# A change to a kernel

A Trainium2 kernel in Tile for eight cores. Each change is traced through the code before it is run; then its result is given, and at the end why.

## The inputs

From the reference program:

~~~python
kernel_name = 'mk_xattn_ffn_d1_seqx_r8_b61e9e'
~~~

The reference program's inputs, by name, type and shape, before any split over the cores:

~~~text
x: bfloat16 [64, 128, 128]
ctx_1024: bfloat16 [64, 120, 128]
L0_xattn_wq: bfloat16 [128, 128]
L0_xattn_bq: bfloat16 [128]
L0_xattn_wk: bfloat16 [128, 128]
L0_xattn_bk: bfloat16 [128]
L0_xattn_wv: bfloat16 [128, 128]
L0_xattn_bv: bfloat16 [128]
L0_xattn_wo: bfloat16 [128, 128]
L0_xattn_bo: bfloat16 [128]
L0_ffn_gate_w: bfloat16 [8, 128]
L0_ffn_expert_bias: bfloat16 [8]
L0_ffn_w1: bfloat16 [8, 128, 352]
L0_ffn_w2: bfloat16 [8, 352, 128]
L0_ffn_w3: bfloat16 [8, 128, 352]
~~~

## The kernel

This version passes the check below.

~~~python
import concourse.bass as bass
import concourse.tile as tile
from concourse import mybir
from concourse.masks import make_identity
F32 = mybir.dt.float32
BF16 = mybir.dt.bfloat16
I32 = mybir.dt.int32
U32 = mybir.dt.uint32
ALU = mybir.AluOpType
ACTF = mybir.ActivationFunctionType
AX = mybir.AxisListType
_AXES = ("core_a", "core_b", "hbm")
def input_shard_spec():
    return {"x": (_AXES, None, None), "ctx_1024": (_AXES, None, None)}
def kernel(tc, ins, outs):
    nc = tc.nc
    S, K, D, H, E, HID = 128, 120, 128, 16, 8, 352
    G = 4
    HP = 384
    W = 258
    out = outs[0]
    with (
        tc.sbuf_pool(name="const", bufs=1) as const,
        tc.sbuf_pool(name="work", bufs=8) as work,
        tc.sbuf_pool(name="probs", bufs=16) as probs,
        tc.psum_pool(name="ps_s", bufs=2) as ps_s,
        tc.psum_pool(name="ps", bufs=3) as ps,
        tc.psum_pool(name="ps_o", bufs=1) as ps_o,
        tc.sbuf_pool(name="moe", bufs=8) as moe,
    ):
        xv = ins["x"].rearrange("(g b) s d -> g (b s) d", g=G).rearrange("g (p i) d -> p g i d", i=2)
        cv = ins["ctx_1024"].rearrange("(g b) s d -> g (b s) d", g=G).rearrange("g (p i) d -> p g i d", i=2)
        xt = const.tile([S, G, 2, D], BF16, name="xt")
        ct = const.tile([K, G, 2, D], BF16, name="ct")
        wraw = const.tile([D, 4, D], BF16, name="wraw")
        brows = const.tile([1, 4, D], BF16, name="brows")
        gw = const.tile([E, D], BF16, name="gw")
        ebias = const.tile([128, E], F32, name="ebias")
        eb8 = const.tile([E, E], BF16, name="eb8")
        ebc = const.tile([E, 1], BF16, name="ebc")
        w1 = const.tile([D, E, HP], BF16, name="w1")
        w3 = const.tile([D, E, HP], BF16, name="w3")
        w2 = const.tile([128, E, 3, D], BF16, name="w2")
        nc.sync.dma_start(out=xt[:, 0], in_=xv[:, 0])
        nc.scalar.dma_start(out=ct[:, 0], in_=cv[:, 0])
        nc.sync.dma_start(out=wraw[:, 0, :], in_=ins["L0_xattn_wq"][:, :])
        nc.scalar.dma_start(out=wraw[:, 1, :], in_=ins["L0_xattn_wk"][:, :])
        nc.sync.dma_start(out=brows[:, 0, :], in_=ins["L0_xattn_bq"][:].unsqueeze(0))
        nc.scalar.dma_start(out=brows[:, 1, :], in_=ins["L0_xattn_bk"][:].unsqueeze(0))
        nc.sync.dma_start(out=eb8[:], in_=ins["L0_ffn_expert_bias"][:].partition_broadcast(E))
        nc.sync.dma_start(out=ebc[:], in_=ins["L0_ffn_expert_bias"][:].unsqueeze(1))
        nc.sync.dma_start(out=wraw[:, 2, :], in_=ins["L0_xattn_wv"][:, :])
        nc.sync.dma_start(out=xt[:, 1:4], in_=xv[:, 1:4])
        nc.sync.dma_start(out=ct[:, 1:4], in_=cv[:, 1:4])
        nc.sync.dma_start(out=wraw[:, 3, :], in_=ins["L0_xattn_wo"][:, :])
        nc.sync.dma_start(out=brows[:, 2, :], in_=ins["L0_xattn_bv"][:].unsqueeze(0))
        nc.sync.dma_start(out=brows[:, 3, :], in_=ins["L0_xattn_bo"][:].unsqueeze(0))
        nc.sync.dma_start(out=gw[:], in_=ins["L0_ffn_gate_w"][:, :])
        nhalf = const.tile([128, 8], F32, name="nhalf")
        ones1 = const.tile([1, 128], BF16, name="ones1")
        ones = const.tile([128, 128], BF16, name="ones")
        warm = const.tile([128, 2, 128], BF16, name="warm")
        ident = const.tile([128, 128], BF16, name="ident")
        mask4 = const.tile([128, 4], F32, name="mask4")
        va = [const.tile([K, 2, H, 9], BF16, name=f"va{g}") for g in range(G)]
        permT = const.tile([E, E], BF16, name="permT")
        order_i = const.tile([1, E], I32, name="order_i")
        ebb = const.tile([E, 128], BF16, name="ebb")
        lt = const.tile([E, E], F32, name="lt")
        ecol = const.tile([E, 1], F32, name="ecol")
        ecb = const.tile([E, 1], BF16, name="ecb")
        place = const.tile([E, E], F32, name="place")
        own = const.tile([E, 1], F32, name="own")
        gt = const.tile([E, E], F32, name="gt")
        eq = const.tile([E, E], F32, name="eq")
        rank = const.tile([E, 1], F32, name="rank")
        wT = [const.tile([D, D], BF16, name=f"wT{i}") for i in range(4)]
        bias_f = const.tile([D, 2], F32, name="bias_f")
        gT = const.tile([D, E], BF16, name="gT")
        xtb = const.tile([S, 2 * G, D], F32, name="xtb")
        bb = const.tile([S, D], F32, name="bb")
        brow = const.tile([1, D], BF16, name="brow")
        bvb = const.tile([D, 1], BF16, name="bvb")
        xh = [const.tile([S, 2, D], BF16, name=f"xh{g}") for g in range(G)]
        qm = [const.tile([D, 4, 2, S], BF16, name=f"qm{g}") for g in range(G)]
        kT = [const.tile([D, 2, K], BF16, name=f"kT{g}") for g in range(G)]
        x1 = [const.tile([S, 2, D], F32, name=f"x1_{g}") for g in range(G)]
        x2 = [const.tile([S, 2, D], BF16, name=f"x2_{g}") for g in range(G)]
        x2T = [const.tile([D, 2, S], BF16, name=f"x2T_{g}") for g in range(G)]
        tri = const.tile([128, 128], BF16, name="tri")
        io8 = const.tile([128, E], F32, name="io8")
        io256 = const.tile([128, 256], BF16, name="io256")
        xs_b = [const.tile([D, W], BF16, name=f"xs{c}") for c in range(8)]
        hT_b = [const.tile([128, 3, W], BF16, name=f"hT{c}") for c in range(8)]
        pos = [const.tile([S, 4, 2], F32, name=f"pos{h}") for h in range(2)]
        sel_s = [const.tile([S, 4, 2], F32, name=f"sel{h}") for h in range(2)]
        wid = [const.tile([1, 4, 8], I32, name=f"wid{h}") for h in range(2)]
        res = [const.tile([S, 2, D], BF16, name=f"res{g}") for g in range(G)]
        every = [const.tile([S, 8, 2 * D], BF16, name=f"every{g}") for g in range(G)]
        ov = out.rearrange("(r g b) s d -> r g (b s) d", r=8, g=G).rearrange("r g (p i) d -> p g r (i d)", i=2)
        sc = 1.0 / (8.0 ** 0.5)
        steps = {}
        def step(key, eng, cost, rank_, after, fn, *args, take=None, give=(), ready=0.0):
            assert key not in steps, key
            steps[key] = dict(
                key=key, eng=eng, cost=cost, rank=rank_, after=list(after), run=lambda: fn(*args),
                take=take, give=give, ready=ready,
            )
        def dve(key, cost, rank_, after, name, *args, ready=0.0, take=None, give=(), **kw):
            step(key, "DVE", cost, rank_, after, lambda: getattr(nc.vector, name)(*args, **kw), ready=ready, take=take, give=give)
        nc.scalar.preload_act_table(ACTF.Exp)
        nc.vector.memset(nhalf[:], -0.5)
        nc.vector.memset(ones1[:], 1.0)
        nc.vector.memset(ones[:], 1.0)
        nc.vector.memset(warm[:], 0.0)
        for g in range(G):
            nc.vector.memset(va[g][:, :, :, 8:9], 1.0)
        make_identity(nc, ident[:])
        dve("mask4", 0.2, 11.7, [], "tensor_reduce",
            mask4[:], ident[:].rearrange("p (g j d) -> p j g d", g=4, j=4), axis=AX.XY, op=ALU.add, ready=11.6)
        def late_constants():
            kw = dict(channel_multiplier=0, allow_small_or_imprecise_dtypes=True)
            nc.gpsimd.memset(lt[:], 1.0)
            nc.gpsimd.affine_select(
                out=lt[:], in_=lt[:], compare_op=ALU.is_gt, fill=0.0, base=0, pattern=[[-1, E]], channel_multiplier=1
            )
            nc.gpsimd.iota(ecol[:], pattern=[[0, 1]], base=0, channel_multiplier=1, allow_small_or_imprecise_dtypes=True)
            nc.gpsimd.iota(place[:, 0:4], pattern=[[-2, 4]], base=6, **kw)
            nc.gpsimd.iota(place[:, 4:8], pattern=[[2, 4]], base=1, **kw)
        def later_constants():
            kw = dict(channel_multiplier=0, allow_small_or_imprecise_dtypes=True)
            nc.gpsimd.memset(tri[:], 1.0)
            nc.gpsimd.affine_select(
                out=tri[:], in_=tri[:], compare_op=ALU.is_gt, fill=0.0, base=0, pattern=[[1, 128]], channel_multiplier=-1
            )
            nc.gpsimd.iota(io8[:], pattern=[[1, E]], base=0, **kw)
            nc.gpsimd.iota(io256[:], pattern=[[1, 256]], base=0, **kw)
        def pads(i):
            if i < 2:
                nc.gpsimd.memset((w1, w3)[i][:, :, HID:HP], 0.0)
            elif i == 2:
                nc.gpsimd.memset(w2[96:128, :, 2, :], 0.0)
            else:
                for c in range(8):
                    nc.gpsimd.memset(xs_b[c][:, 0 : W : W - 1], 0.0)
                    nc.gpsimd.memset(hT_b[c][:, :, 0 : W : W - 1], 0.0)
        step("consts1", "POOL", 0.55, 13.2, [], late_constants)
        step("consts2", "POOL", 0.8, 26.0, [], later_constants)
        for i in range(4):
            step(("pads", i), "POOL", (0.25, 0.25, 0.9, 0.5)[i], 27.0 + i, [], pads, i)
        def expert_order():
            nc.vector.tensor_copy(ecb[:], ecol[:])
            nc.vector.tensor_copy(own[:], ebc[:])
            nc.vector.tensor_scalar(gt[:], eb8[:], own[:], None, ALU.is_gt)
            nc.vector.scalar_tensor_tensor(eq[:], eb8[:], own[:], lt[:], ALU.is_equal, ALU.mult)
            nc.vector.tensor_copy(ebb[:], ebc[:].to_broadcast([E, 128]))
        def expert_rank():
            nc.vector.tensor_tensor(gt[:], gt[:], eq[:], ALU.add)
            nc.vector.tensor_reduce(rank[:], gt[:], axis=AX.X, op=ALU.add)
            nc.vector.tensor_scalar(permT[:], place[:], rank[:], None, ALU.is_equal)
        X = {}
        def order_mm():
            X["orp"] = ps.tile([1, E], F32, name="orp", tag="p")
            nc.tensor.matmul(X["orp"][:], ecb[:], permT[:], start=True, stop=True)
        def expert_loads():
            for p in (3, 4, 2, 5, 1, 6, 0, 7):
                e = nc.sync.value_load(order_i[0:1, p : p + 1], min_val=0, max_val=E - 1)
                one = bass.ds(e, 1)
                nc.sync.dma_start(out=w1[:, p : p + 1, 0:HID], in_=ins["L0_ffn_w1"][one].rearrange("e d h -> d e h"))
                nc.sync.dma_start(out=w3[:, p : p + 1, 0:HID], in_=ins["L0_ffn_w3"][one].rearrange("e d h -> d e h"))
                w2e = ins["L0_ffn_w2"][one]
                nc.sync.dma_start(
                    out=w2[:, p, 0:2, :], in_=w2e[:, 0:256, :].rearrange("e (t h) d -> h (e t) d", t=2)
                )
                nc.sync.dma_start(out=w2[:96, p : p + 1, 2, :], in_=w2e[:, 256:HID, :].rearrange("e h d -> h e d"))
        step("eord", "DVE", 0.65, 17.65, ["consts1"], expert_order, ready=13.5)
        step("erank", "DVE", 0.45, 18.5, ["eord"], expert_rank)
        step("orp", "PE", 0.1, 18.9, ["erank"], order_mm, take="p")
        step("order", "DVE", 0.07, 19.0, ["orp"], lambda: nc.vector.tensor_copy(order_i[:], X["orp"][:]), give=["orp"])
        step("eload", "SP", 0.1, 19.1, ["order"], expert_loads)
        def weight_pe(i):
            X["wtp", i] = ps.tile([D, D], BF16, name="wtp", tag="p")
            nc.tensor.transpose(X["wtp", i][:], wraw[:, i, :], ident[:])
        def weight(i, t, eng, ready):
            copy = nc.scalar.copy if eng == "ACT" else nc.vector.tensor_copy
            step(("wtp", i), "PE", 0.11, t, [], weight_pe, i, take="p", ready=ready)
            step(("wT", i), eng, 0.15, t + 0.3, [("wtp", i)], lambda: copy(wT[i][:], X["wtp", i][:]), give=[("wtp", i)])
        def bias_pe():
            X["bp"] = ps.tile([D, 2], F32, name="bp", tag="p")
            for i in range(2):
                nc.tensor.matmul(X["bp"][:, i : i + 1], brows[:, i, :], ones1[:, 0:1], start=True, stop=True)
        weight(1, 12.4, "ACT", 12.1)
        step("bp", "PE", 0.1, 12.5, [], bias_pe, take="p", ready=12.7)
        step("bias", "DVE", 0.07, 12.7, ["bp"], lambda: nc.vector.tensor_copy(bias_f[:], X["bp"][:]), give=["bp"])
        weight(0, 12.45, "DVE", 12.1)
        weight(2, 14.0, "ACT", 14.1)
        weight(3, 19.5, "ACT", 16.0)
        def gate_pe():
            X["gtp"] = ps.tile([D, 2, E], F32, name="gtp", tag="p")
            nc.tensor.matmul(X["gtp"][:, 0, :], gw[:], permT[:], start=True, stop=True)
            nc.tensor.matmul(X["gtp"][:, 1, :], ebb[:], permT[:], start=True, stop=True)
        def gate_dve():
            nc.vector.tensor_copy(gT[:], X["gtp"][:, 0, :])
            nc.vector.tensor_copy(ebias[:], X["gtp"][:, 1, :])
        def bv_pe():
            X["bvp"] = ps.tile([D, 1], F32, name="bvp", tag="p")
            nc.tensor.matmul(X["bvp"][:], brows[:, 2, :], ones1[:, 0:1], start=True, stop=True)
        def br_pe():
            X["brp"] = ps.tile([1, D], F32, name="brp", tag="p")
            nc.tensor.matmul(X["brp"][:], bvb[:], wT[3][:], start=True, stop=True)
        def bb_pe():
            X["bbp"] = ps.tile([S, D], F32, name="bbp", tag="p")
            nc.tensor.matmul(X["bbp"][:], ones1[:], brow[:], start=True, stop=True)
        def residual(g):
            xf = xt[:].rearrange("p g i d -> p (g i) d")
            nc.gpsimd.tensor_tensor(
                xtb[:, 2 * g : 2 * g + 2], xf[:, 2 * g : 2 * g + 2], bb[:].unsqueeze(1).to_broadcast([S, 2, D]), ALU.add
            )
        step("bvp", "PE", 0.11, 20.0, [], bv_pe, take="p", ready=16.5)
        step("bvb", "DVE", 0.07, 20.25, ["bvp"], lambda: nc.vector.tensor_copy(bvb[:], X["bvp"][:]), give=["bvp"])
        step("brp", "PE", 0.2, 20.6, ["bvb", ("wT", 3)], br_pe, take="p")
        step("brow", "DVE", 0.2, 20.8, ["brp"],
             lambda: nc.vector.tensor_tensor(brow[:], X["brp"][:], brows[:, 3, :], ALU.add), give=["brp"], ready=17.0)
        step("bbp", "PE", 0.11, 21.2, ["brow"], bb_pe, take="p")
        step("bb", "DVE", 0.2, 21.3, ["bbp"], lambda: nc.vector.tensor_copy(bb[:], X["bbp"][:]), give=["bbp"])
        step("gtp", "PE", 0.1, 23.0, ["erank"], gate_pe, take="p", ready=17.5)
        step("gate_w", "DVE", 0.14, 24.7, ["gtp"], gate_dve, give=["gtp"])
        for g in range(G):
            step(("xtb", g), "POOL", 0.62, (22.0, 24.5, 28.5, 31.5)[g], ["bb"], residual, g, ready=14.6)
        def norm_stats(key, src):
            st = X["st", key] = work.tile([128, 2, 6], F32, name="st")
            for i in range(2):
                nc.vector.bn_stats(st[:, i, :], src[:, i, :])
        def norm_aggr(key):
            mv = X["mv", key] = work.tile([128, 2, 2], F32, name="mv")
            for i in range(2):
                nc.vector.bn_aggr(mv[:, i, :], X["st", key][:, i, :])
        def norm_eps(key):
            rs = X["rs", key] = work.tile([128, 2], F32, name="rs")
            nc.vector.tensor_scalar(rs[:], X["mv", key][:, :, 1], 1e-5, None, ALU.add)
        def norm_pow(key):
            rs = X["rs", key]
            nc.gpsimd.tensor_tensor(rs[:], rs[:], nhalf[:, 0:2], ALU.pow)
        def norm_apply(key, src, dst, eng, i):
            mv, rs = X["mv", key], X["rs", key]
            eng.tensor_scalar(dst[:, i, :], src[:, i, :], mv[:, i, 0:1], rs[:, i : i + 1], ALU.subtract, ALU.mult)
        def norm(key, t, src, dst, after, ready=0.0, eng="DVE", cost=0.23):
            step(("stats", key), "DVE", 0.41, t, after, norm_stats, key, src, ready=ready)
            step(("aggr", key), "DVE", 0.15, t + 0.45, [("stats", key)], norm_aggr, key)
            step(("eps", key), "DVE", 0.07, t + 0.6, [("aggr", key)], norm_eps, key)
            step(("pow", key), "POOL", 0.66, t + 0.8, [("eps", key)], norm_pow, key)
            e = nc.vector if eng == "DVE" else nc.gpsimd
            for i in range(2):
                step(("apply", key, i), eng, cost, t + 1.5 + i * cost, [("pow", key)], norm_apply, key, src, dst, e, i)
        def ctx_pe(g):
            X["ctp", g] = ps.tile([D, 2, S], BF16, name="ctp", tag="p")
            for i in range(2):
                nc.tensor.transpose(X["ctp", g][:, i, 0:K], ct[:, g, i, :], ident[:K, :K])
        def ctx_act(g):
            X["cT", g] = work.tile([D, 2, 2, 60], BF16, name="cT")
            nc.scalar.copy(
                X["cT", g][:].rearrange("d b i q -> d i b q"),
                X["ctp", g][:, :, 0:K].rearrange("d i (b q) -> d i b q", b=2),
            )
        def k_pe(g):
            X["kp", g] = ps.tile([D, 2, K], F32, name="kp", tag="p")
            nc.tensor.matmul(X["kp", g][:], wT[1][:], X["cT", g][:], start=True, stop=True)
        def k_act(g):
            nc.scalar.activation(kT[g][:], X["kp", g][:], ACTF.Identity, bias=bias_f[:, 1:2])
        def v_pe(g):
            X["vp", g] = ps.tile([K, 2, D], F32, name="vp", tag="p")
            for b in range(2):
                nc.tensor.matmul(
                    X["vp", g][:, b, :], X["cT", g][:, b].rearrange("d i q -> d (i q)"), wT[2][:], start=True, stop=True
                )
        def v_act(g):
            nc.scalar.copy(va[g][:, :, :, 0:8], X["vp", g][:].rearrange("k b (h d) -> k b h d", h=H))
        def x_pe(g):
            X["xtp", g] = ps.tile([D, 2, S], BF16, name="xtp", tag="p")
            for i in range(2):
                nc.tensor.transpose(X["xtp", g][:, i, :], xh[g][:, i, :], ident[:])
        def x_dve(g):
            X["xhT", g] = work.tile([D, 2, 2, 64], BF16, name="xhT")
            nc.vector.tensor_copy(
                X["xhT", g][:].rearrange("d b i q -> d i b q"), X["xtp", g][:].rearrange("d i (b q) -> d i b q", b=2)
            )
        def q_pe(g):
            X["qp", g] = ps.tile([D, 2, S], F32, name="qp", tag="p")
            nc.tensor.matmul(X["qp", g][:], wT[0][:], X["xhT", g][:], start=True, stop=True)
        def q_dve(g):
            X["qT", g] = work.tile([D, 2, S], BF16, name="qT")
            nc.vector.tensor_scalar(X["qT", g][:], X["qp", g][:], bias_f[:, 0:1], sc, ALU.add, ALU.mult)
        def q_mask(g):
            for j in range(4):
                nc.vector.tensor_scalar(qm[g][:, j], X["qT", g][:], mask4[:, j : j + 1], None, ALU.mult)
        def norm1(g, t):
            if g > 1:
                norm(("a", g), t, xt[:, g], xh[g], [], ready=14.6, eng="POOL", cost=0.76)
            else:
                norm(("a", g), t, xt[:, g], xh[g], [], ready=14.6 if g else 10.9)
        def project(g, tk, tq):
            step(("ctp", g), "PE", 0.21, tk, [], ctx_pe, g, take="p", ready=15.1 if g else 11.5)
            step(("cT", g), "ACT", 0.25, tk + 0.3, [("ctp", g)], ctx_act, g, give=[("ctp", g)])
            step(("kp", g), "PE", 0.2, tk + 0.75, [("cT", g), ("wT", 1)], k_pe, g, take="p")
            step(("vp", g), "PE", 0.21, tk + 0.85, [("cT", g), ("wT", 2)], v_pe, g, take="p")
            step(("kT", g), "ACT", 0.34, tk + 1.2, [("kp", g), "bias"], k_act, g, give=[("kp", g)])
            step(("va", g), "ACT", 0.26, tk + 1.5, [("vp", g)], v_act, g, give=[("vp", g)])
            step(("xtp", g), "PE", 0.21, tq, [("apply", ("a", g), 0), ("apply", ("a", g), 1)], x_pe, g, take="p")
            step(("xhT", g), "DVE", 0.2, tq + 0.3, [("xtp", g)], x_dve, g, give=[("xtp", g)])
            step(("qp", g), "PE", 0.21, tq + 0.6, [("xhT", g), ("wT", 0)], q_pe, g, take="p")
            step(("qT", g), "DVE", 0.39, tq + 0.9, [("qp", g), "bias"], q_dve, g, give=[("qp", g)])
            step(("qm", g), "DVE", 0.79, tq + 1.3, [("qT", g), "mask4"], q_mask, g)
        def score_pe(g, b, half):
            sp = X["sp", g, b, half] = ps_s.tile([K, 2, 4, S], F32, name="sp")
            for g2 in range(2):
                r = 32 * (2 * half + g2)
                nc.tensor.matmul(sp[:, g2], kT[g][r : r + 32, b, :], qm[g][r : r + 32, :, b, :], start=True, stop=True)
        def score_act(g, b, half):
            pt = X["pt", g, b, half] = probs.tile([K, 2, 4, S], BF16, name="pt")
            nc.scalar.activation(pt[:], X["sp", g, b, half][:], ACTF.Exp)
        def value_pe(g, b, half):
            if b == 0 and half == 0:
                X["op", g] = ps_o.tile([S, 2, H, 9], F32, name="op", tag="op")
            pt = X["pt", g, b, half]
            for g2 in range(2):
                for j in range(4):
                    h = 4 * (2 * half + g2) + j
                    nc.tensor.matmul(X["op", g][:, b, h, :], pt[:, g2, j, :], va[g][:, b, h, :], start=True, stop=True)
        def attend(n, t):
            g, b, half = n // 4, (n // 2) % 2, n % 2
            k = (g, b, half)
            step(("sp", k), "PE", 0.44, t - 0.95, [("qm", g), ("kT", g)], score_pe, *k, take="sp")
            step(("exp", k), "ACT", 0.9, t, [("sp", k)], score_act, *k, give=[("sp", k)])
            step(("pv", k), "PE", 0.21, t + 1.05, [("exp", k), ("va", g)], value_pe, *k, take="op" if n % 4 == 0 else None)
        def o_dve(g):
            op = X["op", g]
            rc = X["rc", g]
            X["on", g] = work.tile([S, 2, H, 8], BF16, name="on")
            nc.vector.tensor_tensor(X["on", g][:], op[:, :, :, 0:8], rc[:].to_broadcast([S, 2, H, 8]), ALU.mult)
        def r_dve(g):
            X["rc", g] = work.tile([S, 2, H, 1], F32, name="rc")
            nc.vector.reciprocal(X["rc", g][:], X["op", g][:, :, :, 8:9])
        def o_pe(g):
            X["otp", g] = ps.tile([D, 2, S], BF16, name="otp", tag="p")
            for b in range(2):
                nc.tensor.transpose(X["otp", g][:, b, :], X["on", g][:, b].rearrange("s h d -> s (h d)"), ident[:])
        def oT_dve(g):
            X["oT", g] = work.tile([D, 2, 2, 64], BF16, name="oT")
            nc.vector.tensor_copy(
                X["oT", g][:].rearrange("d i b q -> d b i q"), X["otp", g][:].rearrange("d b (i q) -> d b i q", i=2)
            )
        def wo_pe(g):
            X["ap", g] = ps.tile([S, 2, D], F32, name="ap_", tag="p")
            for i in range(2):
                nc.tensor.matmul(
                    X["ap", g][:, i, :], X["oT", g][:, i].rearrange("d b q -> d (b q)"), wT[3][:], start=True, stop=True
                )
        def x1_dve(g):
            nc.vector.tensor_tensor(x1[g][:], X["ap", g][:], xtb[:, 2 * g : 2 * g + 2], ALU.add)
        def x2_pe(g):
            X["x2tp", g] = ps.tile([D, 2, S], BF16, name="x2tp", tag="p")
            for i in range(2):
                nc.tensor.transpose(X["x2tp", g][:, i, :], x2[g][:, i, :], ident[:])
        def x2_dve(g):
            nc.vector.tensor_copy(x2T[g][:], X["x2tp", g][:])
        def finish(g, t):
            pv = [("pv", (g, b, half)) for b in range(2) for half in range(2)]
            step(("rc", g), "DVE", 0.27, t, pv, r_dve, g)
            step(("on", g), "DVE", 0.34, t + 0.3, [("rc", g)], o_dve, g, give=[pv[0]])
            step(("otp", g), "PE", 0.21, t + 0.9, [("on", g)], o_pe, g, take="p")
            step(("oT", g), "DVE", 0.2, t + 1.2, [("otp", g)], oT_dve, g, give=[("otp", g)])
            step(("ap", g), "PE", 0.21, t + 1.5, [("oT", g), ("wT", 3)], wo_pe, g, take="p")
            step(("x1", g), "DVE", 0.34, t + 1.9, [("ap", g), ("xtb", g)], x1_dve, g, give=[("ap", g)])
            norm(("b", g), t + 2.4, x1[g], x2[g], [("x1", g)], cost=0.26)
            step(("x2tp", g), "PE", 0.21, t + 4.5, [("apply", ("b", g), 0), ("apply", ("b", g), 1)], x2_pe, g, take="p")
            step(("x2T", g), "DVE", 0.2, t + 4.9, [("x2tp", g)], x2_dve, g, give=[("x2tp", g)])
        C = 4
        def gate_logits(h):
            X["lp", h] = ps.tile([S, C, E], F32, name="lp", tag="p")
            for c in range(C):
                nc.tensor.matmul(X["lp", h][:, c, :], x2T[2 * h + c // 2][:, c % 2, :], gT[:], start=True, stop=True)
        def gate_max(h):
            X["mx", h] = work.tile([S, C, 1], F32, name="mx")
            nc.vector.tensor_reduce(X["mx", h][:], X["lp", h][:], axis=AX.X, op=ALU.max)
        def gate_sub(h):
            X["le", h] = work.tile([S, C, E], F32, name="le")
            nc.vector.tensor_tensor(X["le", h][:], X["lp", h][:], X["mx", h][:].to_broadcast([S, C, E]), ALU.subtract)
        def gate_exp(h):
            nc.scalar.activation(X["le", h][:], X["le", h][:], ACTF.Exp)
        def gate_top(h, k):
            le = X["le", h]
            if k == 0:
                sm = X["sm", h] = work.tile([S, C, 1], F32, name="sm")
                nc.vector.tensor_reduce(sm[:], le[:], axis=AX.X, op=ALU.add)
            elif k == 1:
                nc.vector.reciprocal(X["sm", h][:], X["sm", h][:])
            elif k == 2:
                scr = X["scr", h] = work.tile([S, C, 1, E], F32, name="scr")
                nc.vector.tensor_tensor(scr[:, :, 0, :], le[:], X["sm", h][:].to_broadcast([S, C, E]), ALU.mult)
            elif k == 3:
                sb = X["sb", h] = work.tile([S, C, E], F32, name="sb")
                nc.vector.tensor_tensor(
                    sb[:], X["scr", h][:, :, 0, :], ebias[:].unsqueeze(1).to_broadcast([S, C, E]), ALU.add
                )
            elif k == 4:
                top = X["top", h] = work.tile([S, C, 8], F32, name="top")
                for c in range(C):
                    nc.vector.max(top[:, c, :], X["sb", h][:, c, :])
            elif k == 5:
                idx = X["idx", h] = work.tile([S, C, 8], U32, name="idx")
                for c in range(C):
                    nc.vector.max_index(idx[:, c, :], X["top", h][:, c, :], X["sb", h][:, c, :])
            elif k == 6:
                idf = X["idf", h] = work.tile([S, C, 2, 1], F32, name="idf")
                nc.vector.tensor_copy(idf[:, :, :, 0], X["idx", h][:, :, 0:2])
            else:
                iob = io8[:].unsqueeze(1).unsqueeze(1).to_broadcast([S, C, 2, E])
                idf = X["idf", h]
                L = X["L", h] = work.tile([S, C, 2, E], BF16, name="L")
                nc.vector.tensor_tensor(L[:], iob, idf[:].to_broadcast([S, C, 2, E]), ALU.is_gt)
                M = X["M", h] = work.tile([S, C, 2, E], BF16, name="M")
                nc.vector.tensor_tensor(M[:], iob, idf[:].to_broadcast([S, C, 2, E]), ALU.is_equal)
        def gate_count(h):
            M, L = X["M", h], X["L", h]
            pp = X["pp", h] = ps.tile([S, 2, C, E], F32, name="pp", tag="p")
            for j in range(2):
                nc.tensor.matmul(pp[:, 1], ones[:], L[:, :, j, :], start=(j == 0), stop=(j == 1))
            for j in range(2):
                nc.tensor.matmul(pp[:, 0], ones[:], L[:, :, j, :], start=(j == 0), stop=False)
            for j in range(2):
                nc.tensor.matmul(pp[:, 0], tri[:], M[:, :, j, :], start=False, stop=(j == 1))
        def gate_score(h, k):
            if k == 0:
                X["tmp2", h] = work.tile([S, C, 2, E], F32, name="tmp2")
                nc.vector.tensor_tensor(X["tmp2", h][:], X["M", h][:], X["scr", h][:].to_broadcast([S, C, 2, E]), ALU.mult)
            else:
                nc.vector.tensor_reduce(sel_s[h][:].unsqueeze(3), X["tmp2", h][:], axis=AX.X, op=ALU.add)
        def gate_place(h, k):
            pp = X["pp", h]
            if k == 0:
                X["tmp", h] = work.tile([S, C, 2, E], F32, name="tmp")
                nc.vector.tensor_tensor(
                    X["tmp", h][:], X["M", h][:], pp[:, 0].unsqueeze(2).to_broadcast([S, C, 2, E]), ALU.mult
                )
            elif k == 1:
                nc.vector.tensor_reduce(pos[h][:].unsqueeze(3), X["tmp", h][:], axis=AX.X, op=ALU.add)
            else:
                nc.vector.tensor_scalar(wid[h][:, :, 0:4], pp[0:1, 1, :, 1:5], 1.0, None, ALU.add)
                nc.vector.tensor_scalar(wid[h][:, :, 4:8], pp[0:1, 1, :, 4:8], -1.0, 257.0, ALU.mult, ALU.add)
        def route(h, t):
            step(("lp", h), "PE", 0.1, t, [("x2T", 2 * h), ("x2T", 2 * h + 1), "gate_w"], gate_logits, h, take="p")
            step(("gmax", h), "DVE", 0.1, t + 0.2, [("lp", h)], gate_max, h)
            step(("gsub", h), "DVE", 0.1, t + 0.3, [("gmax", h)], gate_sub, h, give=[("lp", h)])
            step(("gexp", h), "ACT", 0.12, t + 0.6, [("gsub", h)], gate_exp, h)
            prev = ("gexp", h)
            for k, cost in enumerate((0.1, 0.09, 0.1, 0.1, 0.31, 0.31, 0.07, 0.27)):
                step(("top", h, k), "DVE", cost, t + 0.8 + 0.25 * k, [prev, "consts2"], gate_top, h, k)
                prev = ("top", h, k)
            step(("pp", h), "PE", 0.16, t + 2.8, [prev], gate_count, h, take="p")
            step(("tmp2", h), "DVE", 0.14, t + 2.85, [prev], gate_score, h, 0)
            step(("sel", h), "DVE", 0.14, t + 3.0, [("tmp2", h)], gate_score, h, 1)
            step(("tmp", h), "DVE", 0.14, t + 3.1, [("pp", h)], gate_place, h, 0)
            step(("wid", h), "DVE", 0.16, t + 3.2, [("pp", h), ("tmp", h)], gate_place, h, 2, give=[("pp", h)])
            step(("pos", h), "DVE", 0.14, t + 3.3, [("tmp", h)], gate_place, h, 1)
        pe_regs = [nc.tensor.alloc_register(f"wreg{i}") for i in range(8)]
        unit = [nc.tensor.alloc_register(f"unit{i}") for i in range(2)]
        for r, v in zip(unit, (1, -1)):
            nc.tensor.reg_mov(r, v)
        shp = [nc.tensor.shape_register(i) for i in range(32)]
        ORDER = (3, 2, 1, 0, 4, 5, 6, 7)
        def shaped(ap, e, c):
            v = ap[:, 0:W] if e < 4 else ap[:, W - 1 :: -1]
            return v.shape_from_register(shp[(c % 4) * 8 + e])
        T = [dict() for _ in range(8)]
        def onehot_dve(c):
            O = T[c]["O"] = moe.tile([S, 2, 256], BF16, name="O")
            for j in range(2):
                at = pos[c // 4][:, c % 4, j : j + 1], sel_s[c // 4][:, c % 4, j : j + 1]
                nc.vector.tensor_scalar(O[:, j, :], io256[:], at[0], at[1], ALU.is_equal, ALU.mult)
        def onehot(c):
            Os = T[c]["Os"] = moe.tile([S, 256], BF16, name="Os")
            nc.gpsimd.tensor_tensor(Os[:], T[c]["O"][:, 0, :], T[c]["O"][:, 1, :], ALU.add)
        def gather(c):
            xp = T[c]["xp"] = ps.tile([D, 256], F32, name="xp", tag="p")
            nc.tensor.matmul(xp[:], x2[c // 2][:, c % 2, :], T[c]["Os"][:], start=True, stop=True)
        def gather_act(c):
            nc.scalar.copy(xs_b[c][:, 1 : W - 1], T[c]["xp"][:])
        def scatter_matrix(c):
            sp = T[c]["scp"] = ps.tile([128, 2, S], BF16, name="scp", tag="p")
            for k in range(2):
                nc.tensor.transpose(sp[:, k, :], T[c]["Os"][:, 128 * k : 128 * k + 128], ident[:])
        def scatter_dve(c):
            T[c]["Sm"] = moe.tile([128, 2, S], BF16, name="Sm")
            nc.vector.tensor_scalar(T[c]["Sm"][:], T[c]["scp"][:], 0.0, None, ALU.is_gt)
        def widths(c):
            nc.tensor.load(pe_regs, wid[c // 4][0:1, c % 4, :])
            for q in range(2):
                way = unit[q]
                nc.tensor.move_shape(
                    [shp[(c % 4) * 8 + 4 * q + k] for k in range(4)],
                    [[(way, pe_regs[4 * q + k])] + [(unit[0], unit[0])] * 3 for k in range(4)],
                )
        def up(c, t):
            hp = T[c][t] = ps_s.tile([128, 2, 512], F32, name="hp", tag="sp")
            for k, w in enumerate((w1, w3)):
                for e in ORDER:
                    nc.tensor.matmul(
                        shaped(hp[:, k], e, c), w[:, e, 128 * t : 128 * t + 128], shaped(xs_b[c], e, c),
                        start=True, stop=True, skip_group_check=True,
                    )
        def silu(c, t):
            a = T[c]["a", t] = moe.tile([128, 256], BF16, name="a")
            h1 = T[c][t][:, 0, 1 : W - 1]
            if c:
                nc.scalar.activation(a[:], h1, ACTF.Silu)
            else:
                nc.scalar.activation(a[:], h1, ACTF.Tanh, scale=0.5)
                T[c]["u", t] = moe.tile([128, 256], F32, name="u")
        def mul(c, t):
            a, hT = T[c]["a", t], hT_b[c][:, t, 1 : W - 1]
            h3 = T[c][t][:, 1, 1 : W - 1]
            if c:
                nc.vector.tensor_tensor(hT, a[:], h3, ALU.mult)
            else:
                nc.vector.scalar_tensor_tensor(hT, T[c]["u", t][:], 0.5, h3, ALU.mult, ALU.mult)
        def mul_u(c, t):
            h1 = T[c][t][:, 0, 1 : W - 1]
            nc.vector.scalar_tensor_tensor(T[c]["u", t][:], T[c]["a", t][:], 1.0, h1, ALU.add, ALU.mult)
        def down(c):
            yp = T[c]["yp"] = ps_o.tile([D, 512], F32, name="yp", tag="op")
            for e in ORDER:
                for t in range(3):
                    nc.tensor.matmul(
                        shaped(yp, e, c), w2[:, e, t, :], shaped(hT_b[c][:, t], e, c),
                        start=(t == 0), stop=(t == 2), skip_group_check=True,
                    )
        def y_rows(c):
            yT = T[c]["yT"] = moe.tile([D, 256], BF16, name="yT")
            nc.scalar.copy(yT[:], T[c]["yp"][:, 1 : W - 1])
        def y_transpose(c):
            ytp = ps.tile([128, 2, D], BF16, name="ytp", tag="p")
            for k in range(2):
                nc.tensor.transpose(ytp[:, k, :], T[c]["yT"][:, 128 * k : 128 * k + 128], ident[:])
            T[c]["ytp"] = ytp
        def y_dve(c):
            T[c]["y"] = moe.tile([128, 2, D], BF16, name="y")
            nc.vector.tensor_copy(T[c]["y"][:], T[c]["ytp"][:])
        def combine(c):
            g, i = c // 2, c % 2
            rp = ps.tile([S, D], F32, name="rp", tag="p")
            for k in range(2):
                nc.tensor.matmul(rp[:], T[c]["Sm"][:, k, :], T[c]["y"][:, k, :], start=(k == 0), stop=(k == 1))
            T[c]["rp"] = rp
        def combine_dve(c):
            g, i = c // 2, c % 2
            nc.vector.tensor_tensor(res[g][:, i, :], T[c]["rp"][:], x1[g][:, i, :], ALU.add)
        norm1(0, 10.9)
        project(0, 13.0, 13.3)
        norm1(1, 15.75)
        norm1(2, 16.4)
        norm1(3, 19.35)
        project(1, 16.9, 17.9)
        project(2, 21.5, 21.0)
        project(3, 26.0, 25.9)
        exps = (16.5, 17.7, 19.2, 20.1, 21.0, 22.15, 23.7, 24.6, 25.5, 26.6, 28.1, 29.0, 29.95, 30.85, 31.75, 32.65)
        for n in range(16):
            attend(n, exps[n])
        finish(0, 21.5)
        finish(1, 26.0)
        finish(2, 30.4)
        route(0, 31.2)
        finish(3, 34.0)
        route(1, 39.1)
        cc_ = tc.collective(replica_groups=[list(range(8))], shared_outs=[t[:] for t in every], sems=G)
        with cc_ as cc:
            def send(g):
                cc.remote_dma_broadcast_einops(
                    every[g][:], res[g][:].rearrange("s i d -> s (i d)"), remote_sem=cc.sems[g], repeat="R p f -> S p R f"
                )
                cc.wait_inc(cc.sems[g], 16, acquire=[every[g][:]])
                nc.sync.dma_start(out=ov[:, g], in_=every[g][:])
            M0, PER = 36.3, 3.3
            for c in range(8):
                t = M0 + PER * c
                h, g = c // 4, c // 2
                step(("O", c), "DVE", 0.4, t - 4.9, [("pos", h), ("sel", h)], onehot_dve, c)
                step(("Os", c), "POOL", 0.5, t - 4.4, [("O", c)], onehot, c)
                step(("wid", c, "pe"), "PE", 0.45, t - 1.2, [("wid", h)] + ([("up", c - 1, 0)] if c else []) + ([("down", c - 4)] if c > 3 else []), widths, c)
                step(("xp", c), "PE", 0.21, t - 3.0, [("Os", c)], gather, c, take="p")
                step(("xs", c), "ACT", 0.26, t - 2.3, [("xp", c), ("pads", 3)], gather_act, c, give=[("xp", c)])
                step(("scp", c), "PE", 0.21, t - 1.5, [("Os", c)], scatter_matrix, c, take="p")
                step(("Sm", c), "DVE", 0.2, t - 1.0, [("scp", c)], scatter_dve, c, give=[("scp", c)])
                for k in range(3):
                    u = t + (0, 1.7, 2.6)[k]
                    step(("up", c, k), "PE", 0.73, u, [("xs", c), ("wid", c, "pe"), ("pads", 0), ("pads", 1)], up, c, k,
                         take="sp", ready=34.0)
                    extra = [("exp", (3, 1, 1))] + ([("gexp", 1)] if c else [])
                    step(("silu", c, k), "ACT", 1.55 if (c, k) == (1, 0) else 0.26, u + 0.7, [("up", c, k)] + extra, silu, c, k)
                    last_ = ("silu", c, k)
                    if not c:
                        step(("u", c, k), "DVE", 0.34, u + 1.0, [last_], mul_u, c, k)
                        last_ = ("u", c, k)
                    step(("mul", c, k), "DVE", 0.34, u + 1.1, [last_], mul, c, k, give=[("up", c, k)])
                step(("down", c), "PE", 1.11, t + PER + 0.7, [("mul", c, k) for k in range(3)] + [("pads", 2)], down, c, take="op")
                step(("yT", c), "ACT", 0.26, t + PER + 1.75, [("down", c)], y_rows, c, give=[("down", c)])
                step(("ytp", c), "PE", 0.21, t + PER + 2.25, [("yT", c)], y_transpose, c, take="p")
                step(("y", c), "DVE", 0.2, t + PER + 2.5, [("ytp", c)], y_dve, c, give=[("ytp", c)])
                step(("rp", c), "PE", 0.21, t + PER + 3.0, [("y", c), ("Sm", c)], combine, c, take="p")
                step(("res", c), "DVE", 0.2, t + PER + 3.3, [("rp", c)], combine_dve, c, give=[("rp", c)])
                if c % 2:
                    step(("send", g), "POOL", 0.05, t + PER + 3.6, [("res", c - 1), ("res", c)], send, g)
            def stream():
                wp = ps.tile([128, 2, 128], F32, name="warm", tag="p")
                nc.tensor.matmul(wp[:], ident[:], warm[:], start=True, stop=True)
            for n in range(150):
                step(("warm", n), "PE", 0.21, 200.0 + n, [("warm", n - 1)] if n else [], stream, take="p", give=[("warm", n)], ready=34.0)
            def schedule():
                slots = {"p": 3, "sp": 2, "op": 1}
                free = {k: [0.0] * n for k, n in slots.items()}
                busy = {e: 9.0 for e in ("PE", "ACT", "DVE", "POOL", "SP")}
                end, done_by, held, order = {}, {}, {}, []
                left = dict(steps)
                while left:
                    best = None
                    for st in left.values():
                        if any(d not in end for d in st["after"]):
                            continue
                        e = st["eng"]
                        t = max(busy[e], st["ready"], min(st["rank"], 150.0) - 4.0 if st["rank"] < 150.0 else 0.0)
                        for d in st["after"]:
                            t = max(t, end[d] + (0.17 if done_by[d] != e else 0.12 if e == "DVE" else 0.0))
                        if st["take"]:
                            if not free[st["take"]]:
                                continue
                            t = max(t, min(free[st["take"]]) + 0.15)
                        score = (t + 0.0, st["rank"])
                        cand = (max(t, busy[e]), st["rank"], st)
                        if best is None or (round(cand[0], 2), cand[1]) < (round(best[0], 2), best[1]):
                            best = cand
                    t, _, st = best
                    e = st["eng"]
                    k = st["key"]
                    cost = st["cost"] * (0.7 if e == "PE" and t > 40.0 else 1.0)
                    end[k], done_by[k] = t + cost, e
                    busy[e] = end[k]
                    if st["take"]:
                        free[st["take"]].remove(min(free[st["take"]]))
                        held[k] = st["take"]
                    for x in st["give"]:
                        free[held.pop(x)].append(end[k])
                    order.append((t, st))
                    del left[k]
                return order
            order = schedule()
            with tc.manual_schedule(
                engines={mybir.EngineType.PE, mybir.EngineType.Activation, mybir.EngineType.DVE, mybir.EngineType.Pool}
            ):
                last = max(t for t, st in order if st["key"][0] == "up")
                order = [o for o in order if o[1]["key"][0] != "warm" or o[0] < last]
                for _, st in sorted(order, key=lambda o: o[0]):
                    st["run"]()
~~~

## The check

Each version is built for the chip and then run in the instruction-level simulator with its race detector on. The run must end, and the outputs must be finite and agree with the reference within bounds. A version can fail by a data race, a semaphore race, a deadlock, NaN or inf, wrong values, a read of memory that it has not written, or a refusal by the build. The simulator fills memory that was never written with NaN and refuses most reads of bytes that still belong to an earlier tile. Tile gives a tile its slot at its first write; tiles of one tag take their slots in the order in which the code first writes them, while other ready work may be reordered; a deadlock over slots is found when the kernel is built.

## Change 1, to the kernel above

~~~diff
--- before.py
+++ after.py
@@ -9,6 +9,7 @@
 ALU = mybir.AluOpType
 ACTF = mybir.ActivationFunctionType
 AX = mybir.AxisListType
+ENGINES = [mybir.EngineType.PE, mybir.EngineType.Activation, mybir.EngineType.DVE, mybir.EngineType.Pool]
 _AXES = ("core_a", "core_b", "hbm")
 def input_shard_spec():
     return {"x": (_AXES, None, None), "ctx_1024": (_AXES, None, None)}
@@ -84,6 +85,12 @@
         xh = [const.tile([S, 2, D], BF16, name=f"xh{g}") for g in range(G)]
         qm = [const.tile([D, 4, 2, S], BF16, name=f"qm{g}") for g in range(G)]
         kT = [const.tile([D, 2, K], BF16, name=f"kT{g}") for g in range(G)]
+        on = [const.tile([S, 2, H, 8], BF16, name=f"on{g}") for g in range(G)]
+        rcs = const.tile([S, G, 2, H, 1], F32, name="rcs")
+        fine = const.tile([S, G, 2 * H], BF16, name="fine")
+        clip = const.tile([S, G, 2 * H], F32, name="clip")
+        least = const.tile([1, 1], F32, name="least")
+        redo_i = const.tile([1, 1], I32, name="redo_i")
         x1 = [const.tile([S, 2, D], F32, name=f"x1_{g}") for g in range(G)]
         x2 = [const.tile([S, 2, D], BF16, name=f"x2_{g}") for g in range(G)]
         x2T = [const.tile([D, 2, S], BF16, name=f"x2T_{g}") for g in range(G)]
@@ -333,17 +340,15 @@
             step(("exp", k), "ACT", 0.9, t, [("sp", k)], score_act, *k, give=[("sp", k)])
             step(("pv", k), "PE", 0.21, t + 1.05, [("exp", k), ("va", g)], value_pe, *k, take="op" if n % 4 == 0 else None)
         def o_dve(g):
-            op = X["op", g]
-            rc = X["rc", g]
-            X["on", g] = work.tile([S, 2, H, 8], BF16, name="on")
-            nc.vector.tensor_tensor(X["on", g][:], op[:, :, :, 0:8], rc[:].to_broadcast([S, 2, H, 8]), ALU.mult)
+            nc.vector.tensor_tensor(
+                on[g][:], X["op", g][:, :, :, 0:8], rcs[:, g].to_broadcast([S, 2, H, 8]), ALU.mult
+            )
         def r_dve(g):
-            X["rc", g] = work.tile([S, 2, H, 1], F32, name="rc")
-            nc.vector.reciprocal(X["rc", g][:], X["op", g][:, :, :, 8:9])
+            nc.vector.reciprocal(rcs[:, g], X["op", g][:, :, :, 8:9])
         def o_pe(g):
             X["otp", g] = ps.tile([D, 2, S], BF16, name="otp", tag="p")
             for b in range(2):
-                nc.tensor.transpose(X["otp", g][:, b, :], X["on", g][:, b].rearrange("s h d -> s (h d)"), ident[:])
+                nc.tensor.transpose(X["otp", g][:, b, :], on[g][:, b].rearrange("s h d -> s (h d)"), ident[:])
         def oT_dve(g):
             X["oT", g] = work.tile([D, 2, 2, 64], BF16, name="oT")
             nc.vector.tensor_copy(
@@ -363,11 +368,61 @@
                 nc.tensor.transpose(X["x2tp", g][:, i, :], x2[g][:, i, :], ident[:])
         def x2_dve(g):
             nc.vector.tensor_copy(x2T[g][:], X["x2tp", g][:])
+        LOW, HIGH = 2.0**-60, 2.0**100
+        def check_sums(g0, g1):
+            r = rcs[:, g0:g1].rearrange("s g b h o -> s g (b h o)")
+            nc.vector.tensor_scalar(clip[:, g0:g1], r, 1.0 / HIGH, 1.0 / LOW, ALU.max, ALU.min)
+            nc.vector.tensor_tensor(fine[:, g0:g1], clip[:, g0:g1], r, ALU.is_equal)
+        def count_fine():
+            X["fp"] = ps.tile([1, G * 2 * H], F32, name="fp", tag="p")
+            nc.tensor.matmul(X["fp"][:], ones[:, 0:1], fine[:], start=True, stop=True)
+        def redo_flag():
+            nc.vector.tensor_reduce(least[:], X["fp"][:], axis=AX.X, op=ALU.min)
+            nc.vector.tensor_scalar(redo_i[:], least[:], S + 0.5, None, ALU.is_lt)
+        def guarded_attention(g):
+            op = X["op", g] = ps_o.tile([S, 2, H, 9], F32, name="op", tag="op")
+            for b in range(2):
+                for hb in range(4):
+                    r = 32 * hb
+                    sp = ps.tile([S, 4, K], F32, name="gsp", tag="p")
+                    for j in range(4):
+                        nc.tensor.matmul(
+                            sp[:, j, :], qm[g][r : r + 32, j, b, :], kT[g][r : r + 32, b, :], start=True, stop=True
+                        )
+                    mx = work.tile([S, 4, 1], F32, name="gmx")
+                    nc.vector.tensor_reduce(mx[:], sp[:], axis=AX.X, op=ALU.max)
+                    ds = work.tile([S, 4, K], F32, name="gds", bufs=2)
+                    nc.vector.tensor_tensor(ds[:], sp[:], mx[:].to_broadcast([S, 4, K]), ALU.subtract)
+                    pr = work.tile([S, 4, K], BF16, name="gpr", bufs=2)
+                    nc.scalar.activation(pr[:], ds[:], ACTF.Exp)
+                    tp = ps.tile([K, 4, S], BF16, name="gtp_", tag="p")
+                    for j in range(4):
+                        nc.tensor.transpose(tp[:, j, :], pr[:, j, :], ident[:])
+                    pt = work.tile([K, 4, S], BF16, name="gpt", bufs=2)
+                    nc.vector.tensor_copy(pt[:], tp[:])
+                    for j in range(4):
+                        h = 4 * hb + j
+                        nc.tensor.matmul(op[:, b, h, :], pt[:, j, :], va[g][:, b, h, :], start=True, stop=True)
+        redone = []
+        def redo():
+            flag = nc.values_load(
+                redo_i[0:1, 0:1], engines=ENGINES, min_val=0, max_val=1,
+            )
+            with tc.If(flag > 0):
+                for g in range(G):
+                    guarded_attention(g)
+                    r_dve(g)
+                    o_dve(g)
+                for st in redone:
+                    st["run"]()
         def finish(g, t):
             pv = [("pv", (g, b, half)) for b in range(2) for half in range(2)]
             step(("rc", g), "DVE", 0.27, t, pv, r_dve, g)
             step(("on", g), "DVE", 0.34, t + 0.3, [("rc", g)], o_dve, g, give=[pv[0]])
-            step(("otp", g), "PE", 0.21, t + 0.9, [("on", g)], o_pe, g, take="p")
+            if g > 1:
+                g0 = 0 if g == 2 else 3
+                step(("fine", g), "DVE", 0.25, t + (3.0 if g < 3 else 0.25), [("rc", k) for k in range(g0, g + 1)], check_sums, g0, g + 1)
+            step(("otp", g), "PE", 0.21, t + 0.9, [("on", g)] + ([("redo",)] if g == 3 else []), o_pe, g, take="p")
             step(("oT", g), "DVE", 0.2, t + 1.2, [("otp", g)], oT_dve, g, give=[("otp", g)])
             step(("ap", g), "PE", 0.21, t + 1.5, [("oT", g), ("wT", 3)], wo_pe, g, take="p")
             step(("x1", g), "DVE", 0.34, t + 1.9, [("ap", g), ("xtb", g)], x1_dve, g, give=[("ap", g)])
@@ -583,9 +638,9 @@
             for c in range(8):
                 t = M0 + PER * c
                 h, g = c // 4, c // 2
-                step(("O", c), "DVE", 0.4, t - 4.9, [("pos", h), ("sel", h)], onehot_dve, c)
+                step(("O", c), "DVE", 0.4, t - 4.9, [("pos", h), ("sel", h), ("redo",)], onehot_dve, c)
                 step(("Os", c), "POOL", 0.5, t - 4.4, [("O", c)], onehot, c)
-                step(("wid", c, "pe"), "PE", 0.45, t - 1.2, [("wid", h)] + ([("up", c - 1, 0)] if c else []) + ([("down", c - 4)] if c > 3 else []), widths, c)
+                step(("wid", c, "pe"), "PE", 0.45, t - 1.2, [("wid", h), ("redo",)] + ([("up", c - 1, 0)] if c else []) + ([("down", c - 4)] if c > 3 else []), widths, c)
                 step(("xp", c), "PE", 0.21, t - 3.0, [("Os", c)], gather, c, take="p")
                 step(("xs", c), "ACT", 0.26, t - 2.3, [("xp", c), ("pads", 3)], gather_act, c, give=[("xp", c)])
                 step(("scp", c), "PE", 0.21, t - 1.5, [("Os", c)], scatter_matrix, c, take="p")
@@ -614,6 +669,16 @@
                 nc.tensor.matmul(wp[:], ident[:], warm[:], start=True, stop=True)
             for n in range(150):
                 step(("warm", n), "PE", 0.21, 200.0 + n, [("warm", n - 1)] if n else [], stream, take="p", give=[("warm", n)], ready=34.0)
+            step("fp", "PE", 0.1, 36.0, [("fine", 2), ("fine", 3)], count_fine, take="p")
+            step("flag", "DVE", 0.16, 36.0, ["fp"], redo_flag, give=["fp"])
+            done = [("x2T", g) for g in range(3)] + [(k, 0) for k in ("sel", "pos", "wid")]
+            step(("redo",), "ALL", 0.7, 36.0, ["flag", ("on", 3)] + done, redo)
+            for g in range(3):
+                keys = [(k, g) for k in ("otp", "oT", "ap", "x1")] + [(k, ("b", g)) for k in ("stats", "aggr", "eps", "pow")]
+                keys += [("apply", ("b", g), i) for i in range(2)] + [("x2tp", g), ("x2T", g)]
+                redone += [steps[k] for k in keys]
+            keys = [(k, 0) for k in ("lp", "gmax", "gsub", "gexp")] + [("top", 0, k) for k in range(8)]
+            redone += [steps[k] for k in keys + [(k, 0) for k in ("pp", "tmp2", "sel", "tmp", "wid", "pos")]]
             def schedule():
                 slots = {"p": 3, "sp": 2, "op": 1}
                 free = {k: [0.0] * n for k, n in slots.items()}
@@ -626,7 +691,8 @@
                         if any(d not in end for d in st["after"]):
                             continue
                         e = st["eng"]
-                        t = max(busy[e], st["ready"], min(st["rank"], 150.0) - 4.0 if st["rank"] < 150.0 else 0.0)
+                        at = busy[e] if e != "ALL" else max(busy[k] for k in busy if k != "SP")
+                        t = max(at, st["ready"], min(st["rank"], 150.0) - 4.0 if st["rank"] < 150.0 else 0.0)
                         for d in st["after"]:
                             t = max(t, end[d] + (0.17 if done_by[d] != e else 0.12 if e == "DVE" else 0.0))
                         if st["take"]:
@@ -634,7 +700,7 @@
                                 continue
                             t = max(t, min(free[st["take"]]) + 0.15)
                         score = (t + 0.0, st["rank"])
-                        cand = (max(t, busy[e]), st["rank"], st)
+                        cand = (t, st["rank"], st)
                         if best is None or (round(cand[0], 2), cand[1]) < (round(best[0], 2), best[1]):
                             best = cand
                     t, _, st = best
@@ -642,7 +708,8 @@
                     k = st["key"]
                     cost = st["cost"] * (0.7 if e == "PE" and t > 40.0 else 1.0)
                     end[k], done_by[k] = t + cost, e
-                    busy[e] = end[k]
+                    for who in ([e] if e != "ALL" else [k for k in busy if k != "SP"]):
+                        busy[who] = end[k]
                     if st["take"]:
                         free[st["take"]].remove(min(free[st["take"]]))
                         held[k] = st["take"]
@@ -653,7 +720,7 @@
                 return order
             order = schedule()
             with tc.manual_schedule(
-                engines={mybir.EngineType.PE, mybir.EngineType.Activation, mybir.EngineType.DVE, mybir.EngineType.Pool}
+                engines=set(ENGINES)
             ):
                 last = max(t for t, st in order if st["key"][0] == "up")
                 order = [o for o in order if o[1]["key"][0] != "warm" or o[0] < last]
~~~

### Trace

1. The diff, in order.
 - `ENGINES`: a list of PE, Activation, DVE and Pool.
 - New const tiles: `on[g]`, `rcs`, `fine`, `clip`, `least`, `redo_i`.
 - `o_dve`, `r_dve`, `o_pe`: move from rotating `work` tiles to `on[g]` and `rcs[:, g]`.
 - `check_sums`, `count_fine`, `redo_flag`: a range test on the reciprocals. Buffers are `clip`, `fine`, PSUM `fp` (tag "p"), `least`, `redo_i`.
 - `guarded_attention`: second softmax path; PSUM tags "op" and "p"; work tiles `gmx`, `gds`, `gpr`, `gpt`.
 - `redo`: register load on four engines and `tc.If`, replaying the steps in `redone`.
 - `finish`: adds ("fine", 2) and ("fine", 3); ("otp", 3) waits for redo.
 - ("O", c) and ("wid", c, "pe") wait for redo.
 - Steps "fp", "flag", ("redo",), and the `redone` list.
 - `schedule`: an "ALL" engine. `manual_schedule`: `set(ENGINES)`.

2. Is `rcs` fully written before use? `nc.vector.reciprocal(rcs[:, g], ...)` writes [S,2,16,1] for each g. ("fine",2) follows rc 0, 1, 2 and covers 0:3; ("fine",3) follows rc 3 and covers 3:4. So `fine` holds all 4 × 32 = 128 columns before "fp", which lists both. The output `fp` is [1,128] fp32, 512 bytes, one bank. `ones[:, 0:1]` is [128,1], both operands bf16 on 128 partitions. Closed.

3. What does the flag become? A column of `fine` sums to at most 128. The test is `least[:], S + 0.5, None, ALU.is_lt`, so 128 < 128.5 is true even when every sum is good. The flag is always 1, within `max_val=1`, and the If body runs on every input. The question is therefore whether the redo path is itself correct, not whether it is skipped.

4. Shapes in `guarded_attention`. For hb = 0, r = 0: lhsT `qm[g][0:32, j, b, :]` is [32,128], rhs `kT[g][0:32, b, :]` is [32,120], output [128,120], the transpose of `score_pe`'s product with the same mask index j. `qm` already carries the bias and `sc`. `gsp` is 4·120·4 = 1920 bytes, inside 2048. hb = 3 uses rows 96:128, heads 12..15, agreeing with `h = 4 * (2 * half + g2) + j`.

 The maximum runs over the last axis, keys. `pr` is [128,4,120] bf16; each transpose gives [120,128] bf16 with `ident`, and `gtp_` is 4·128·2 = 1024 bytes. `pt[:, j, :]` against `va[g][:, b, h, :]` gives [128,9], with the denominator in column 8. Subtracting one maximum per row scales numerator and denominator alike. The values agree up to rounding.

5. Could row tiles collide in PSUM? The Trainium skill's page on PSUM says different row tiles must not write one bank at once. The four matmuls of one `sp` share one row tile. The next hb takes another "p" buffer; when a slot returns, its DVE reader must have finished, and that reader followed the earlier matmuls. `op` is written only by matmuls on 120 rows. Each DVE instruction has one PSUM input: `ds` reads `sp` plus SBUF `mx`, and `on` reads `op` plus SBUF `rcs`. No conflict remains.

6. Slots. "op" has one buffer. Before redo, its last holder is `X["op", 3]`, whose final reader is ("on", 3), a dependency of redo. Inside, g = 0 writes `op`, `r_dve(0)` and `o_dve(0)` read it, then g = 1 takes it; this repeats through g = 3. After the block, "down" takes it, downstream of ("O", c), hence of redo.

 "p" has three buffers. Inside, `gsp` dies at the subtraction and `gtp_` at the copy. Is any "p" tile open across the If? `fp` ends at "flag"; `pp` of h = 0 ends at ("wid",0); xp, scp and lp 1 all follow redo, and each `warm` tile has no reader. No circular wait appears.

7. Does the replay see complete inputs and run in dependency order? For g = 0..2 the list is otp, oT, ap, x1, stats, aggr, eps, pow, both applies, x2tp, x2T, which is the dependency order. Then come lp, gmax, gsub, gexp, top 0..7, pp, tmp2, sel, tmp, wid, pos. `sel` reads `tmp2`; `wid` and `tmp` read `pp`; `pos` reads `tmp`. Each closure looks up `X` at call time, so it uses tiles allocated during the replay.

 `on[g]` and `rcs[:, g]` are rewritten by `r_dve(g)` and `o_dve(g)` before the list. The loop covers g = 3 also, and ("otp", 3) waits for redo, so it reads the redone `on[3]`.

8. Could a later reader miss the redone data, or hold an If-local tile? Users of `x1`, `x2`, `pos`, `sel_s` and `wid` come through ("O", c) or ("wid", c, "pe"), both listing ("redo",). gather follows Os, which follows O. route(1) needs x2T 3, hence otp 3, hence redo. These tiles are const; no `work` tile of g < 3 or h = 0 is read afterwards. The first-pass steps finished earlier: `done` holds x2T 0..2, sel, pos and wid.

9. Scheduler. For "ALL", `at` is the maximum busy time over PE, ACT, DVE and POOL, and those are all advanced to redo's end. Every earlier-picked step starts no later, every later one starts after, so sorting keeps the block in place. The comprehension's `k` is local in Python 3. Warm steps tie with redo at PE's busy time, and rank 36 beats 200. All keys used in `redone` exist by then: `finish` and `route` were called before the collective block.

10. The branch. The block contains only PE, ACT, DVE and Pool work: `norm_pow` is Pool, `gate_exp` ACT, and no DMA appears. The register is loaded on precisely those engines. Whether the builder demands the value on SP too is not visible in the printed lines. `redo_i` is int32 in SBUF written from fp32 1.0, a legal DVE conversion.

11. Space. `on` and `rcs` add about 2.5 KiB and replace eight-buffer work tiles; `gds`, `gpr`, `gpt` with two buffers add about 7.6 KiB. Growth is small. PSUM stays at 4 + 3 + 1 = 8 banks.

12. Weighing: the threshold makes the guarded path unconditional, but that path computes the same attention and replays each dependent result. The riskiest access is the replay's second write of `x1`, `x2` and the routing tiles, closed by the ("redo",) dependencies of ("O", c), ("wid", c, "pe") and ("otp", 3). What remains is builder handling of the If. The forecast is a pass.

Verdict before the run: it passes the check (chance of passing: 76 in 100).

### Result

The version passed the check.

## Why change 1 passed

A near version was refused by the build:

~~~text
AssertionError: tensor_tensor on nc.gpsimd: is_equal with in0 dt.float32, in1 dt.float32 and out dt.bfloat16 has no Pool-engine datapath: with a floating-point out the Pool engine runs only pow, or add, subtract and mult on floating-point inputs (neuron-cc: NCC_IBIR766 "the Pool engine only supports pow/add/subtract/mult for float TensorTensor", or NCC_IXCG966 / NCC_IXCG083 when in0 is a 32- or 64-bit integer); use nc.vector.tensor_tensor
~~~

From that version to this one:

~~~diff
--- before.py
+++ after.py
@@ -370,8 +370,8 @@
             nc.vector.tensor_copy(x2T[g][:], X["x2tp", g][:])
         LOW, HIGH = 2.0**-60, 2.0**100
-        def check_sums(g, eng):
-            r = rcs[:, g].rearrange("s b h o -> s (b h o)")
-            eng.tensor_scalar(clip[:, g], r, 1.0 / HIGH, 1.0 / LOW, ALU.max, ALU.min)
-            eng.tensor_tensor(fine[:, g], clip[:, g], r, ALU.is_equal)
+        def check_sums(g0, g1):
+            r = rcs[:, g0:g1].rearrange("s g b h o -> s g (b h o)")
+            nc.vector.tensor_scalar(clip[:, g0:g1], r, 1.0 / HIGH, 1.0 / LOW, ALU.max, ALU.min)
+            nc.vector.tensor_tensor(fine[:, g0:g1], clip[:, g0:g1], r, ALU.is_equal)
         def count_fine():
             X["fp"] = ps.tile([1, G * 2 * H], F32, name="fp", tag="p")
@@ -420,6 +420,7 @@
             step(("rc", g), "DVE", 0.27, t, pv, r_dve, g)
             step(("on", g), "DVE", 0.34, t + 0.3, [("rc", g)], o_dve, g, give=[pv[0]])
-            eng, who = (nc.gpsimd, "POOL") if g < 3 else (nc.vector, "DVE")
-            step(("fine", g), who, 0.5 if g < 3 else 0.2, t + (2.0 if g < 3 else 0.25), [("rc", g)], check_sums, g, eng)
+            if g > 1:
+                g0 = 0 if g == 2 else 3
+                step(("fine", g), "DVE", 0.25, t + (3.0 if g < 3 else 0.25), [("rc", k) for k in range(g0, g + 1)], check_sums, g0, g + 1)
             step(("otp", g), "PE", 0.21, t + 0.9, [("on", g)] + ([("redo",)] if g == 3 else []), o_pe, g, take="p")
             step(("oT", g), "DVE", 0.2, t + 1.2, [("otp", g)], oT_dve, g, give=[("otp", g)])
@@ -669,5 +670,5 @@
             for n in range(150):
                 step(("warm", n), "PE", 0.21, 200.0 + n, [("warm", n - 1)] if n else [], stream, take="p", give=[("warm", n)], ready=34.0)
-            step("fp", "PE", 0.1, 36.0, [("fine", g) for g in range(G)], count_fine, take="p")
+            step("fp", "PE", 0.1, 36.0, [("fine", 2), ("fine", 3)], count_fine, take="p")
             step("flag", "DVE", 0.16, 36.0, ["fp"], redo_flag, give=["fp"])
             done = [("x2T", g) for g in range(3)] + [(k, 0) for k in ("sel", "pos", "wid")]
~~~

The place that could most easily break is the new range test. `check_sums` compares `clip` with `rcs`, both F32, into `fine`, which is BF16, using `ALU.is_equal`. The near version passed `eng`, and `eng, who = (nc.gpsimd, "POOL") if g < 3 else (nc.vector, "DVE")` sent groups 0 to 2 to Pool. The build refused it: `is_equal` with float32 inputs and bfloat16 out "has no Pool-engine datapath". With a floating-point out, a `tensor_tensor` on Pool runs only pow, or add, subtract and mult on floating-point inputs. That rule comes from the message, which also names `nc.vector.tensor_tensor` as the place for it. The present line, `nc.vector.tensor_tensor(fine[:, g0:g1], clip[:, g0:g1], r, ALU.is_equal)`, is that call, and both remaining "fine" steps are scheduled on "DVE". The `tensor_tensor` calls that stay on Pool, such as `ALU.pow` in `norm_pow`, are on the allowed list.

The code then makes the redo unconditional. Each column sum of `fine` is at most 128 and the test is against `S + 0.5`, or 128.5. The arm therefore ran in the passing simulation. Its rewritten results reach later readers through the ("redo",) dependency of ("O", c), ("wid", c, "pe") and ("otp", 3). The path with the arm skipped is not run.

On a chip. No chip run of this version is shown, and a pass in the simulator leaves that open.

The trace in hindsight. Steps 7 and 8 carried the forecast, with step 3 showing that the redo arm always runs. Step 9 has a slip: "Warm steps tie with redo at PE's busy time". Redo's `at` is the maximum over PE, ACT, DVE and POOL, so they tie only when PE is the latest; otherwise warm steps start earlier and are picked first, harmlessly. Step 2 checked the coverage and shapes of `fine`, but no step tested which engine may run `is_equal` with a float out, the point at which the near version fell. Step 10 left open whether the builder needs the register on SP; the pass settles that the listed engines suffice for this build.

To carry over. When a change adds a comparison through `tensor_tensor`, check its op and its input and output dtypes against what the chosen engine runs: by the message, Pool with a floating-point out runs only pow, or add, subtract and mult on floating-point inputs.
